# A change to a kernel

A Trainium2 kernel in raw Bass. Each change is traced through the code before it is run; then its result is given, and at the end why.

## The inputs

From the reference program:

~~~python
kernel_name = 'mk_dlrm_tower_d1_rec_r8_2c91ea'
~~~

The reference program's inputs, by name, type and shape:

~~~text
dense_ctx: float32 [1024, 16]
ids: int32 [1024, 32]
tbl_0: float32 [1250, 16]
tbl_1: float32 [125000, 16]
tbl_2: float32 [1000, 16]
tbl_3: float32 [125000, 16]
tbl_4: float32 [1000, 16]
tbl_5: float32 [12500, 16]
tbl_6: float32 [1250, 16]
tbl_7: float32 [1000, 16]
tbl_8: float32 [1000, 16]
tbl_9: float32 [125000, 16]
tbl_10: float32 [1000, 16]
tbl_11: float32 [1000, 16]
tbl_12: float32 [1250, 16]
tbl_13: float32 [125000, 16]
tbl_14: float32 [1000, 16]
tbl_15: float32 [12500, 16]
tbl_16: float32 [125000, 16]
tbl_17: float32 [1000, 16]
tbl_18: float32 [1250, 16]
tbl_19: float32 [125000, 16]
tbl_20: float32 [12500, 16]
tbl_21: float32 [1000, 16]
tbl_22: float32 [1250, 16]
tbl_23: float32 [12500, 16]
tbl_24: float32 [12500, 16]
tbl_25: float32 [125000, 16]
tbl_26: float32 [1000, 16]
tbl_27: float32 [1000, 16]
tbl_28: float32 [1000, 16]
tbl_29: float32 [1250, 16]
tbl_30: float32 [12500, 16]
tbl_31: float32 [12500, 16]
W_top1: float32 [208, 512]
b_top1: float32 [512]
W_top2: float32 [512, 256]
b_top2: float32 [256]
W_top3: float32 [256, 1]
L0_rec_W0: float32 [32, 32, 64]
L0_rec_W1: float32 [32, 64, 64]
L0_rec_W2: float32 [32, 64, 64]
~~~

## The kernel

This version passes the check below. Lines that stand in the diff are not repeated here, as marked.

~~~python
import concourse.bass as bass
from concourse import mybir
from contextlib import ExitStack
def cin_tower_kernel(nc, dense_ctx, ids, tables, w_top1, b_top1, w_top2, b_top2, w_top3,
                     w_cin0, w_cin1, w_cin2, y_out):
    fp32, bf16, i32 = mybir.dt.float32, mybir.dt.bfloat16, mybir.dt.int32
    ALU, ACT = mybir.AluOpType, mybir.ActivationFunctionType
    P = 128
    BATCH, FIELDS = ids.shape
    EMB = tables[0].shape[1]
    HID = w_cin1.shape[2]
    CTX = dense_ctx.shape[1]
    TOP1, TOP2 = w_top1.shape[1], w_top2.shape[1]
    BT = P
    TILES = BATCH // BT
    PAR = 2
    HALF = 512
    N = 2 * HALF
    DQ = HALF // BT
    ND = N // BT
    PARTS = 3
    SK = PARTS * FIELDS
    ROWS = FIELDS * HID // P
    ROTS = 5
# ... lines 25 to 52 stand in the diff
        eng.wait_ge(sem, value)
    with ExitStack() as ctx:
        def sb(name, shape, dt=fp32):
            return ctx.enter_context(nc.sbuf_tensor(name, shape, dt))
# ... lines 57 to 63 stand in the diff
        t1b = sb("t1b", [HID + CTX, TOP1])
        t2 = sb("t2", [P, TOP1 // P, TOP2])
        t3 = sb("t3", [P, TOP2 // P])
        b1 = sb("b1", [P, TOP1 // P])
        b2 = sb("b2", [P, TOP2 // P])
        ident = sb("ident", [P, P])
# ... lines 70 to 104 stand in the diff
        s_top = sem("s_top")
        s_idx = sem("s_idx")
        s_dense = sem("s_dense")
        s_ident0 = sem("s_ident0")
        s_ident = sem("s_ident")
        s_const = sem("s_const")
        s_sel = sem("s_sel")
        s_w0sum = sem("s_w0sum")
        s_gather = sem("s_gather")
        s_split = sem("s_split")
        s_add = [sem(f"s_add{n}") for n in range(1, 4)]
        s_parts = sem("s_parts")
# ... lines 117 to 122 stand in the diff
        s_x3 = sem("s_x3")
        s_sum1 = sem("s_sum1")
        s_sum2 = sem("s_sum2")
        s_sum3 = sem("s_sum3")
        s_tower = sem("s_tower")
        s_act = sem("s_act")
        s_y = sem("s_y")
        block = ctx.enter_context(nc.Block())
        @block.sync
        def _(sp):
            def load_tile(i):
                if not (isinstance(i, int) and i == 0):
                    sp.wait_ge(s_gather, i * FIELDS * 16)
                sp.dma_start(idx[:, :], ids[bass.ts(i, BT), :]).then_inc(s_idx, 16)
            def load_dense(i):
                if not (isinstance(i, int) and i == 0):
                    sp.wait_ge(s_tower, (i - 1) * 4 + 1)
                sp.dma_start(dense[:, :], dense_ctx[bass.ts(i, BT), :]).then_inc(s_dense, 16)
            def store(i):
# ... lines 142 to 148 stand in the diff
            load_dense(0)
            sp.dma_start(w1[:, :, :], w_cin1.rearrange("m h k -> (m h) k").rearrange("(t p) k -> p t k", p=P)).then_inc(s_w12, 16)
            sp.dma_start(w2[:, :, :], w_cin2.rearrange("m h k -> (m h) k").rearrange("(t p) k -> p t k", p=P)).then_inc(s_w12, 16)
            sp.wait_ge(s_wide, 64)
            for q in range(RQ):
                at = slice(q * FIELDS, (q + 1) * FIELDS)
                sp.dma_start(w0[at, :, :], bass.AP(w0_wide.tensor, q * HID, [
                    [(2 * FIELDS + 1) * HID, FIELDS], [RQ * HID, ROTS], [1, HID]])).then_inc(s_w0, 16)
                sp.dma_start(w0_mirror[at, :, :], bass.AP(w0_tall.tensor, q * FIELDS * HID, [
                    [(FIELDS + 1) * HID, FIELDS], [RQ * FIELDS * HID, ROTS], [1, HID]])).then_inc(s_w0, 16)
            sp.dma_start(t1a[:, :], w_top1[0:P, :]).then_inc(s_top, 16)
            sp.dma_start(t1b[:, :], w_top1[P:, :]).then_inc(s_top, 16)
            sp.dma_start(t2[:, :, :], w_top2.rearrange("(t p) n -> p t n", p=P)).then_inc(s_top, 16)
            sp.dma_start(t3[:, :], w_top3.rearrange("(t p) o -> p (t o)", p=P),
                         allow_slow_non_contiguous=True).then_inc(s_top, 16)
            sp.dma_start(b1[:, :], b_top1.rearrange("(t p) -> p t", p=P),
                         allow_slow_non_contiguous=True).then_inc(s_top, 16)
# ... lines 166 to 177 stand in the diff
            nc.gpsimd.memset(zero[:, :], 0.0).then_inc(s_ident0, 1)
            zeros = zero[:, :].to_broadcast([P, FIELDS * EMB])
            nc.gpsimd.memset(ident[:, :], 0.0).then_inc(s_ident0, 1)
            pool.wait_ge(s_ident0, 2)
            nc.gpsimd.affine_select(out=ident[:, :], in_=ident[:, :], compare_op=ALU.not_equal, fill=1.0,
                                    base=0, pattern=[[-1, P]], channel_multiplier=1).then_inc(s_ident, 1)
            def gather(i):
                pool.drain()
                for f in range(FIELDS):
                    pool.indirect_dma_start(
                        out=emb[:, f * EMB:(f + 1) * EMB], out_offset=None, in_=tables[f],
                        in_offset=bass.IndirectOffsetOnAxis(ap=idx[:, f:f + 1], axis=0)).then_inc(s_gather, 16)
            def split(i):
                pool.drain()
                nc.gpsimd.tensor_tensor(parts[:, 0, :], emb[:, :], zeros, ALU.add).then_inc(s_split, 1)
                pool.wait_ge(s_split, i * 3 + 1)
                nc.gpsimd.tensor_tensor(rest[:, :], emb[:, :], parts[:, 0, :], ALU.subtract).then_inc(s_split, 1)
                pool.wait_ge(s_split, i * 3 + 2)
                nc.gpsimd.tensor_tensor(parts[:, 1, :], rest[:, :], zeros, ALU.add).then_inc(s_split, 1)
                pool.wait_ge(s_split, i * 3 + 3)
                nc.gpsimd.tensor_tensor(parts[:, 2, :], rest[:, :], parts[:, 1, :], ALU.subtract).then_inc(s_parts, 1)
            def sum_d(x, lo, layer, i, par, out, done):
# ... lines 200 to 206 stand in the diff
                pool.wait_ge(add, base + 2)
                a, b = t[r, HALF:HALF + BT], t[r, HALF + BT:HALF + q]
                if par == 0:
                    nc.gpsimd.tensor_tensor(half_sum[r, layer, :], a, b, ALU.add).then_inc(done, 1)
                else:
                    nc.gpsimd.tensor_tensor(t[r, 0:BT], a, b, ALU.add).then_inc(add, 1)
                    pool.wait_ge(add, base + 3)
                    nc.gpsimd.tensor_tensor(out, t[r, 0:BT], half_sum[r, layer, :], ALU.add).then_inc(done, 1)
            def sum1(i, par, *also):
                pool.drain()
# ... lines 217 to 223 stand in the diff
                    pool.wait_ge(sem_, value)
                pool.wait_ge(s_x2, i * PAR + par + 1)
                sum_d(x2, HID, 1, i, par, za[HID:P, :], s_sum2)
            def sum3(i, par, *also):
                pool.drain()
                for sem_, value in also:
# ... lines 230 to 259 stand in the diff
            dve.wait_ge(s_ident, 1)
            nc.vector.tensor_copy(ident_h[:, :], ident[:, :])
            nc.vector.tensor_tensor(fold[:, :], ident[0:SK, 0:FIELDS], ident[0:SK, FIELDS:2 * FIELDS],
                                    ALU.add).then_inc(s_const, 1)
            dve.wait_ge(s_const, 1)
            for c in range(2):
# ... lines 266 to 340 stand in the diff
                if stage == 1:
                    pe.wait_ge(s_sum1, (i + 1) * PAR)
                    pe.wait_ge(s_sum2, (i + 1) * PAR)
                    pe.wait_ge(s_sum3, (i + 1) * PAR)
                    for m in range(TOP1 // P):
                        cols = slice(m * P, (m + 1) * P)
                        nc.tensor.matmul(tower[:, cols], t1a[:, cols], za[:, :], start=True, stop=False)
                        mm = nc.tensor.matmul(tower[:, cols], t1b[:, cols], zb[:, :], start=False, stop=True)
                if stage == 2:
                    for m in range(TOP2 // P):
                        cols = slice(m * P, (m + 1) * P)
                        for k in range(TOP1 // P):
                            mm = nc.tensor.matmul(tower[:, cols], t2[:, k, cols], h1[:, k, :],
                                                  start=(k == 0), stop=(k == TOP1 // P - 1))
                if stage == 3:
                    for k in range(TOP2 // P):
                        mm = nc.tensor.matmul(tower[0:1, 0:BT], t3[:, k:k + 1], h2[:, k, :],
                                              start=(k == 0), stop=(k == TOP2 // P - 1))
# ... lines 359 to 403 stand in the diff
                period(i, 0)
                period(i, 1)
            period(TILES - 1, 0)
            period(TILES - 1, 1, last=True)
            for stage in range(4):
# ... lines 409 to 444 stand in the diff
                    act.wait_ge(s_sum3, p)
                for c in range(2):
                    done = nc.scalar.activation(x3[:, c * HALF:(c + 1) * HALF], acc2[c * HID:(c + 1) * HID, :], ACT.Relu)
                done.then_inc(s_x3, 1)
            def tower_step(i, stage):
                act.wait_ge(s_tower, i * 4 + stage + 1)
                if stage == 0:
                    done = nc.scalar.activation(zb[HID:HID + CTX, :], tower[0:CTX, 0:BT], ACT.Copy)
                if stage == 1:
                    for m in range(TOP1 // P):
                        done = nc.scalar.activation(h1[:, m, :], tower[:, m * P:(m + 1) * P], ACT.Relu, bias=b1[:, m:m + 1])
                if stage == 2:
                    for m in range(TOP2 // P):
                        done = nc.scalar.activation(h2[:, m, :], tower[:, m * P:(m + 1) * P], ACT.Relu, bias=b2[:, m:m + 1])
                if stage == 3:
                    done = nc.scalar.activation(yv[:, :], tower[0:1, 0:BT], ACT.Copy)
# ... lines 461 to 487 stand in the diff
            with act.Fori(1, TILES - 1) as i:
                period(i, 0)
                period(i, 1)
            period(TILES - 1, 0)
            period(TILES - 1, 1, last=True)
            relu3(TILES * PAR - 1, last=True)
            for stage in range(4):
                tower_step(TILES - 1, stage)
def kernel(**inputs):
    import numpy as np
    import concourse.bacc as bacc
    from concourse.bass_utils import run_bass_kernel_spmd
    nc = bacc.Bacc("TRN2", target_bir_lowering=False, num_devices=1)
    arrays, aps = {}, {}
    for name, value in inputs.items():
        a = np.ascontiguousarray(value)
        arrays[f"in_{name}"] = a
        aps[name] = nc.dram_tensor(f"in_{name}", a.shape, mybir.dt.from_np(a.dtype), kind="ExternalInput").ap()
    batch, fields = inputs["ids"].shape
    y = nc.dram_tensor("out_y", (batch, 1), mybir.dt.float32, kind="ExternalOutput").ap()
    cin_tower_kernel(nc, aps["dense_ctx"], aps["ids"], [aps[f"tbl_{f}"] for f in range(fields)],
                     aps["W_top1"], aps["b_top1"], aps["W_top2"], aps["b_top2"], aps["W_top3"],
                     aps["L0_rec_W0"], aps["L0_rec_W1"], aps["L0_rec_W2"], y)
    return run_bass_kernel_spmd(nc, [arrays], core_ids=[0]).results[0]["out_y"]
~~~

## The check

Each version is built for the chip and then run in the instruction-level simulator with its race detector on. The run must end, and the outputs must be finite and agree with the reference within bounds. A version can fail by a data race, a semaphore race, a deadlock, NaN or inf, wrong values, a read of memory that it has not written, or a refusal by the build. The simulator fills memory that was never written with NaN and refuses most reads of bytes that still belong to an earlier tile.

## Change 1, to the kernel above

~~~diff
--- before.py
+++ after.py
@@ -25,28 +25,51 @@
     RQ = P // FIELDS
     NROT = ROTS * RQ
     SYM = FIELDS - NROT
-    A0, B0, C0 = 0, ROWS, ROWS + ROTS
-    STEPS = 2 * ROWS + ROTS
+    DMA_ROWS = 12
+    GROUP = 4
+    GROUPS = DMA_ROWS // GROUP
+    AHEAD = 4
+    N0, C0 = ROWS - AHEAD, ROWS
+    STEPS = 2 * ROWS
     RING = 4
-    EARLY = 11
     JOBS = [[] for _ in range(STEPS)]
-    for k in range(ROWS - EARLY):
-        JOBS[A0 + k].append(("row", EARLY + k))
-    JOBS[A0 + 6].append(("stack", 0))
-    for k in range(1 + ROTS):
-        JOBS[A0 + 8 + k].append(("rot", k))
-    for t in range(EARLY):
-        JOBS[C0 + (3 * t) // 2].append(("row", t))
-    PER_PERIOD = ROWS + 1 + 1 + ROTS
-    FIRST_JOBS = [("stack", 0)] + [("rot", k) for k in range(1 + ROTS)] + [("row", t) for t in range(EARLY)]
-    TOWER_AT = {7: 0, 17: 1, 20: 2, 23: 3}
+    for t in range(DMA_ROWS, ROWS):
+        at = C0 + t + 2
+        JOBS[at % STEPS].append(("row", t, 1 if at < STEPS else 0))
+    JOBS[C0 + 1].append(("stack", 0, 2))
+    JOBS[C0 + 3].append(("field", 0, 2))
+    for k in range(ROTS):
+        JOBS[C0 + 4 + 2 * k].append(("rot", k, 2))
+    SUM0_AT = {s: s for s in range(ROTS)}
+    PROLOGUE = [("stack", 0, 0), ("field", 0, 0)] + [("rot", k, 0) for k in range(ROTS)]
+    LATER = [("row", t, 0) for t in range(DMA_ROWS, ROWS) if C0 + t + 2 < STEPS]
+    FIRST_JOBS = [list(x) for x in JOBS]
+    FIRST_JOBS[1].append(("stack", 0, 1))
+    FIRST_JOBS[2].append(("field", 0, 1))
+    for k in range(ROTS):
+        FIRST_JOBS[3 + k].append(("rot", k, 1))
+    FIRST_SUM0_AT = {5 + k: k for k in range(ROTS)}
+    TOWER_AT = {9: 0, 12: 1, 15: 2, 18: 3}
+    PERIODS = TILES * PAR
+    def jobs_of(p, s):
+        found = FIRST_JOBS[s] if p == 0 else JOBS[s]
+        return [(kind, k, up) for kind, k, up in found if p is None or p + up < PERIODS]
+    NUMBER = {}
+    for kind, k, p in PROLOGUE + LATER:
+        NUMBER[kind, k, p] = len(NUMBER)
+    for p in range(PERIODS):
+        for s in range(STEPS):
+            for kind, k, up in jobs_of(p, s):
+                NUMBER[kind, k, p + up] = len(NUMBER)
+    PER_PERIOD = sum(len(x) for x in JOBS)
+    def job_no(kind, k, p):
+        return NUMBER[kind, k, p] if isinstance(p, int) else NUMBER[kind, k, 4] + (p - 4) * PER_PERIOD
+    def job_buffer(kind, k, par, p):
+        return job_no(kind, k, p if isinstance(p, int) else 4 + par) % 2
     def step_no(p, s, last=False):
-        return p * STEPS + ROTS + s - (ROTS if last and s >= C0 else 0)
-    def job_no(p, j):
-        return p * PER_PERIOD + len(FIRST_JOBS) + j
-    STACK_JOB, ROT_JOB, ROW_JOB = ROWS - EARLY, ROWS - EARLY + 1, ROWS - EARLY + 2 + ROTS
-    def row_job(p, t):
-        return job_no(p - 1, ROW_JOB + t) if t < EARLY else job_no(p, t - EARLY)
+        return p * STEPS + AHEAD + s - (AHEAD if last and s >= C0 else 0)
+    def slot(par, t):
+        return par * DMA_ROWS + t if t < DMA_ROWS else DMA_ROWS + t
     def wait_for(eng, sem, value):
         if isinstance(value, int) and value <= 0:
             return
@@ -57,7 +80,6 @@
         def sem(name):
             return ctx.enter_context(nc.semaphore(name))
         w0 = sb("w0", [P, ROTS, HID])
-        w0_mirror = sb("w0_mirror", [P, ROTS, HID])
         w1 = sb("w1", [P, ROWS, HID])
         w2 = sb("w2", [P, ROWS, HID])
         t1a = sb("t1a", [P, TOP1])
@@ -70,35 +92,39 @@
         ident_h = sb("ident_h", [P, P], bf16)
         fold = sb("fold", [SK, FIELDS])
         unit = sb("unit", [SK, 2 * FIELDS], bf16)
-        sel_row = sb("sel_row", [SK, ROWS, P], bf16)
-        sel_rot = sb("sel_rot", [SK, 1 + ROTS, P], bf16)
+        sel_row = sb("sel_row", [SK, ROWS - DMA_ROWS, P], bf16)
+        sel_rot = sb("sel_rot", [SK, ROTS, P], bf16)
+        row_col = sb("row_col", [FIELDS, 2, HID])
         idx = sb("idx", [P, FIELDS], i32)
         emb = sb("emb", [P, FIELDS * EMB])
         zero = sb("zero", [P, 1])
-        rest = sb("rest", [P, FIELDS * EMB])
         parts = sb("parts", [P, PARTS, FIELDS * EMB], bf16)
         dense = sb("dense", [P, CTX])
-        stack = sb("stack", [SK, N], bf16)
-        rows = sb("rows", [P, ROWS, N])
-        rots = sb("rots", [P, 1 + ROTS, N])
-        prod = sb("prod", [P, RING + 1, N])
-        x1 = sb("x1", [P, N])
+        stack = [sb(f"stack{n}", [SK, N], bf16) for n in range(2)]
+        x3_field = sb("x3_field", [HID + FIELDS, N])
+        x3, field = x3_field[0:HID, :], x3_field[HID:HID + FIELDS, :]
+        rows = sb("rows", [P, DMA_ROWS + ROWS, N])
+        squares = sb("squares", [P, ROTS, N])
+        prod = sb("prod", [P, RING, N])
+        x1 = [sb(f"x1{n}", [P, N]) for n in "ab"]
         x2 = sb("x2", [P, N])
-        x3 = sb("x3", [HID, N])
-        tmp = [sb(f"tmp{n}", [P, HALF + HALF // 2]) for n in range(1, 4)]
+        tmp = sb("tmp", [P, HALF + HALF // 2])
+        rest = tmp[:, 0:FIELDS * EMB]
         half_sum = sb("half_sum", [P, 3, BT])
         za = sb("za", [P, BT])
         zb = sb("zb", [HID + CTX, BT])
         h1 = sb("h1", [P, TOP1 // P, BT])
+        w0_mirror = h1[:, :, :].rearrange("p m b -> p (m b)")[:, 0:ROTS * HID].rearrange("p (t k) -> p t k", k=HID)
         h2 = sb("h2", [P, TOP2 // P, BT])
         yv = sb("yv", [1, BT])
         spread = [ctx.enter_context(nc.psum_tensor(f"spread{i}", [P, N], fp32)) for i in range(2)]
         acc0 = ctx.enter_context(nc.psum_tensor("acc0", [P, HALF], fp32))
-        acc1 = ctx.enter_context(nc.psum_tensor("acc1", [P, HALF], fp32))
+        acc1 = [ctx.enter_context(nc.psum_tensor(f"acc1{n}", [P, HALF], fp32)) for n in "ab"]
         acc2 = ctx.enter_context(nc.psum_tensor("acc2", [P, HALF], fp32))
-        tower = ctx.enter_context(nc.psum_tensor("tower", [P, HALF], fp32))
+        tower = acc0
         w0_wide = nc.dram_tensor("w0_wide", [FIELDS, 2 * FIELDS, HID], fp32, kind="Internal").ap()
         w0_tall = nc.dram_tensor("w0_tall", [2 * FIELDS, FIELDS, HID], fp32, kind="Internal").ap()
+        field_dram = nc.dram_tensor("field_dram", [2, FIELDS, N], fp32, kind="Internal").ap()
         s_wide = sem("s_wide")
         s_w0 = sem("s_w0")
         s_w12 = sem("s_w12")
@@ -117,6 +143,10 @@
         s_spread = sem("s_spread")
         s_copied = sem("s_copied")
         s_prod = sem("s_prod")
+        s_field = sem("s_field")
+        s_rows = [sem(f"s_rows{g}") for g in range(GROUPS)]
+        s_sum0 = sem("s_sum0")
+        s_w0loads = sem("s_w0loads")
         s_used = sem("s_used")
         s_x1 = sem("s_x1")
         s_x2 = sem("s_x2")
@@ -142,7 +172,27 @@
                 sp.wait_ge(s_act, (i + 1) * 4)
                 sp.dma_start(y_out[bass.ts(i, BT), :].rearrange("b o -> o b"), yv[:, :]).then_inc(s_y, 16)
                 sp.wait_ge(s_y, (i + 1) * 16)
+            def field_out(p, par):
+                sp.wait_ge(s_copied, job_no("field", 0, p) + 1)
+                if not (isinstance(p, int) and p < 2):
+                    for g in range(GROUPS):
+                        sp.wait_ge(s_rows[g], (p - 1) * 32)
+                sp.dma_start(field_dram[par, :, :], field[:, :]).then_inc(s_field, 16)
+                sp.wait_ge(s_field, (p + 1) * 16)
+            def rows_in(p, par):
+                for g in range(GROUPS):
+                    if not (isinstance(p, int) and p < 2):
+                        sp.wait_ge(s_prod, step_no(p - 2, C0 + g * GROUP + GROUP - 1) + 1)
+                    first = slot(par, g * GROUP)
+                    for c in range(2):
+                        src = bass.AP(field_dram.tensor, (par * FIELDS + 2 * g * GROUP + c) * N,
+                                      [[0, HID], [2 * N, GROUP], [1, N]])
+                        sp.dma_start(rows[c * HID:(c + 1) * HID, first:first + GROUP, :], src).then_inc(s_rows[g], 16)
             load_tile(0)
+            sp.dma_start(prod[0:FIELDS, 0:2, :].rearrange("a x y -> a (x y)"),
+                         w_cin0.rearrange("a b k -> a (b k)")).then_inc(s_w0loads, 16)
+            sp.dma_start(prod[0:FIELDS, 2:4, :].rearrange("b x y -> b (x y)").rearrange("b (a k) -> b a k", k=HID),
+                         w_cin0.rearrange("a b k -> b a k")).then_inc(s_w0loads, 16)
             for c in range(2):
                 sp.dma_start(w0_wide[:, c * FIELDS:(c + 1) * FIELDS, :], w_cin0).then_inc(s_wide, 16)
                 sp.dma_start(w0_tall[c * FIELDS:(c + 1) * FIELDS, :, :], w_cin0).then_inc(s_wide, 16)
@@ -166,12 +216,28 @@
             sp.dma_start(b2[:, :], b_top2.rearrange("(t p) -> p t", p=P),
                          allow_slow_non_contiguous=True).then_inc(s_top, 16)
             load_tile(1)
-            with sp.Fori(1, TILES - 1) as i:
-                load_tile(i + 1)
-                store(i - 1)
-                load_dense(i)
-            store(TILES - 2)
-            load_dense(TILES - 1)
+            for p in range(2):
+                field_out(p, p)
+                rows_in(p, p)
+            def turn(i, ids_too=True, first=False, last=False):
+                if ids_too and not first:
+                    load_tile(i + 2)
+                if not last:
+                    field_out(i * PAR + 2, 0)
+                    rows_in(i * PAR + 2, 0)
+                if first:
+                    load_tile(2)
+                else:
+                    store(i - 1)
+                    load_dense(i)
+                if not last:
+                    field_out(i * PAR + 3, 1)
+                    rows_in(i * PAR + 3, 1)
+            turn(0, first=True)
+            with sp.Fori(1, TILES - 2) as i:
+                turn(i)
+            turn(TILES - 2, ids_too=False)
+            turn(TILES - 1, ids_too=False, last=True)
             store(TILES - 1)
         @block.gpsimd
         def _(pool):
@@ -200,7 +266,7 @@
                 r = slice(lo, lo + HID)
                 q = HALF // 2
                 add, base = s_add[layer], i * 5 + 2 * par
-                t = tmp[layer]
+                t = tmp
                 nc.gpsimd.tensor_tensor(t[r, 0:HALF], x[r, 0:HALF], x[r, HALF:N], ALU.add).then_inc(add, 1)
                 pool.wait_ge(add, base + 1)
                 nc.gpsimd.tensor_tensor(t[r, HALF:HALF + q], t[r, 0:q], t[r, q:HALF], ALU.add).then_inc(add, 1)
@@ -217,7 +283,7 @@
                 for sem_, value in also:
                     pool.wait_ge(sem_, value)
                 pool.wait_ge(s_x1, i * PAR + par + 1)
-                sum_d(x1, 0, 0, i, par, za[0:HID, :], s_sum1)
+                sum_d(x1[par], 0, 0, i, par, za[0:HID, :], s_sum1)
             def sum2(i, par, *also):
                 pool.drain()
                 for sem_, value in also:
@@ -230,30 +296,32 @@
                     pool.wait_ge(sem_, value)
                 pool.wait_ge(s_x3, i * PAR + par + 1)
                 sum_d(x3, 0, 2, i, par, zb[0:HID, :], s_sum3)
-            def turn(i, first=False, last=False):
+            def turn(i, more=True, first=False):
                 if not first:
                     sum3(i - 1, 1)
-                if last:
-                    sum1(i, 0)
+                sum1(i, 0)
+                sum2(i, 0)
+                sum3(i, 0)
+                if more:
+                    sum1(i, 1, (s_idx, (i + 3) * 16))
+                    gather(i + 2)
+                    sum2(i, 1, (s_gather, (i + 3) * FIELDS * 16))
+                    split(i + 2)
                 else:
-                    sum1(i, 0, (s_idx, (i + 2) * 16))
-                if not last:
-                    gather(i + 1)
-                    sum2(i, 0, (s_gather, (i + 2) * FIELDS * 16))
-                    split(i + 1)
-                else:
-                    sum2(i, 0)
-                sum3(i, 0)
-                sum1(i, 1)
-                sum2(i, 1)
-            pool.wait_ge(s_idx, 16)
-            gather(0)
-            pool.wait_ge(s_gather, FIELDS * 16)
-            split(0)
+                    sum1(i, 1)
+                    sum2(i, 1)
+            for i in range(2):
+                pool.wait_ge(s_idx, (i + 1) * 16)
+                gather(i)
+                pool.wait_ge(s_gather, (i + 1) * FIELDS * 16)
+                if i == 1:
+                    pool.wait_ge(s_spread, job_no("stack", 0, 1) + 1)
+                split(i)
             turn(0, first=True)
-            with pool.Fori(1, TILES - 1) as i:
+            with pool.Fori(1, TILES - 2) as i:
                 turn(i)
-            turn(TILES - 1, last=True)
+            turn(TILES - 2, more=False)
+            turn(TILES - 1, more=False)
             sum3(TILES - 1, 1)
         @block.vector
         def _(dve):
@@ -266,75 +334,98 @@
                 nc.vector.tensor_tensor(unit[:, c * FIELDS:(c + 1) * FIELDS], fold[:, :],
                                         ident[0:SK, 2 * FIELDS:3 * FIELDS], ALU.add).then_inc(s_const, 1)
             dve.wait_ge(s_const, 3)
-            nc.vector.tensor_copy(sel_rot[:, 0, :].rearrange("p (q m) -> p q m", q=RQ),
-                                  unit[:, 0:FIELDS].unsqueeze(1).to_broadcast([SK, RQ, FIELDS]))
             for j in range(NROT):
-                nc.vector.tensor_copy(sel_rot[:, 1 + j // RQ, (j % RQ) * FIELDS:(j % RQ + 1) * FIELDS],
-                                      unit[:, j:j + FIELDS])
+                nc.vector.tensor_tensor(sel_rot[:, j // RQ, (j % RQ) * FIELDS:(j % RQ + 1) * FIELDS],
+                                        unit[:, 0:FIELDS], unit[:, j:j + FIELDS], ALU.add)
             nc.vector.tensor_copy(sel_row[:, :, :].rearrange("p t (c h) -> p (t c) h", h=HID),
-                                  unit[:, 0:FIELDS].unsqueeze(2).to_broadcast([SK, FIELDS, HID])).then_inc(s_sel, 1)
+                                  unit[:, 2 * DMA_ROWS:FIELDS].unsqueeze(2)
+                                  .to_broadcast([SK, FIELDS - 2 * DMA_ROWS, HID])).then_inc(s_sel, 1)
             dve.wait_ge(s_w0, 2 * RQ * 16)
             for q in range(RQ):
                 at = slice(q * FIELDS, (q + 1) * FIELDS)
                 ts = [t for t in range(ROTS) if 1 <= t * RQ + q <= SYM]
                 span = slice(ts[0], ts[-1] + 1)
                 last = nc.vector.tensor_tensor(w0[at, span, :], w0[at, span, :], w0_mirror[at, span, :], ALU.add)
-            last.then_inc(s_w0sum, 1)
-            def pairs(p, k, n):
-                dve.wait_ge(s_copied, job_no(p - 1, ROT_JOB + 1 + k) + 1)
-                if k < RING:
-                    wait_for(dve, s_used, n - RING + 1)
-                nc.vector.tensor_tensor(prod[:, k, :], rots[:, 0, :], rots[:, 1 + k, :], ALU.mult).then_inc(s_prod, 1)
-            def outer(p, t, x, n, back=RING):
-                dve.wait_ge(s_copied, row_job(p, t) + 1)
-                wait_for(dve, s_used, n - back + 1)
-                nc.vector.tensor_tensor(prod[:, t % RING, :], rows[:, t, :], x[:, :], ALU.mult).then_inc(s_prod, 1)
-            def period(p, last=False):
-                dve.wait_ge(s_x1, p + 1)
+            last.then_inc(s_const, 1)
+            dve.wait_ge(s_w0loads, 32)
+            for c in range(2):
+                nc.vector.tensor_reduce(row_col[:, c, :], prod[0:FIELDS, 2 * c:2 * c + 2, :]
+                                        .rearrange("a x y -> a (x y)").rearrange("a (b k) -> a k b", k=HID),
+                                        mybir.AxisListType.X, ALU.add).then_inc(s_const, 1)
+            dve.wait_ge(s_const, 6)
+            nc.vector.tensor_scalar(w0[:, :, :], w0[:, :, :], 0.5, None, ALU.mult).then_inc(s_const, 1)
+            nc.vector.tensor_tensor(row_col[:, 0, :], row_col[:, 0, :], row_col[:, 1, :], ALU.add).then_inc(s_const, 1)
+            dve.wait_ge(s_const, 8)
+            nc.vector.scalar_tensor_tensor(out=w0[0:FIELDS, 0, :], in0=row_col[:, 0, :], scalar=-0.125,
+                                           in1=w0[0:FIELDS, 0, :], op0=ALU.mult, op1=ALU.add).then_inc(s_w0sum, 1)
+            def outer(p, par, layer, t, n):
+                if layer == 1 and t >= DMA_ROWS:
+                    dve.wait_ge(s_copied, job_no("row", t, p) + 1)
+                if layer == 1 and t < DMA_ROWS and t % GROUP == 0:
+                    dve.wait_ge(s_rows[t // GROUP], (p + 1) * 32)
+                if layer == 1 and t == 0:
+                    dve.wait_ge(s_x1, p + 1)
+                if layer == 2 and t == 0:
+                    dve.wait_ge(s_x2, p + 1)
+                wait_for(dve, s_used, n - RING + 1)
+                nc.vector.tensor_tensor(prod[:, t % RING, :], rows[:, slot(par, t), :],
+                                        x1[par][:, :] if layer == 1 else x2[:, :], ALU.mult).then_inc(s_prod, 1)
+            def period(i, par, last=False):
+                p = i * PAR + par
+                for t in range(AHEAD, ROWS):
+                    outer(p, par, 1, t, step_no(p, t - AHEAD))
+                if not last:
+                    for t in range(AHEAD):
+                        outer(p + 1, 1 - par, 1, t, step_no(p, N0 + t))
                 for t in range(ROWS):
-                    outer(p, t, x1, step_no(p, A0 + t))
-                if not last:
-                    for k in range(ROTS):
-                        pairs(p + 1, k, step_no(p, B0 + k))
-                dve.wait_ge(s_x2, p + 1)
-                for t in range(ROWS):
-                    outer(p, t, x2, step_no(p, C0 + t, last), RING + (t < RING and not last))
-            for k in range(ROTS):
-                pairs(0, k, k)
-            period(0)
-            period(1)
+                    outer(p, par, 2, t, step_no(p, C0 + t, last))
+            for t in range(AHEAD):
+                outer(0, 0, 1, t, t)
+            period(0, 0)
+            period(0, 1)
             with dve.Fori(1, TILES - 1) as i:
-                period(i * PAR)
-                period(i * PAR + 1)
-            period(TILES * PAR - 2)
-            period(TILES * PAR - 1, last=True)
+                period(i, 0)
+                period(i, 1)
+            period(TILES - 1, 0)
+            period(TILES - 1, 1, last=True)
         @block.tensor
         def _(pe):
-            def spread_job(kind, k, n, buf, par):
-                wait_for(pe, s_copied, n if (kind, k) == ("rot", 0) else n - 1)
-                out = spread[buf]
+            def job(kind, k, p, par):
+                n = job_no(kind, k, p)
+                wait_for(pe, s_copied, job_no("stack", 0, p) + 1 if kind == "field" else n - 1)
+                out = spread[job_buffer(kind, k, par, p)]
                 if kind == "stack":
                     lhs = parts[:, :, :].rearrange("b s (m d) -> b s m d", d=EMB)
                     for d in range(ND):
                         last = nc.tensor.matmul(out[0:SK, d * BT:(d + 1) * BT], lhs[:, :, :, par * ND + d],
                                                 ident_h[:, :], start=True, stop=True)
                 else:
-                    sel = sel_row if kind == "row" else sel_rot
+                    if kind == "row":
+                        sel = sel_row[:, k - DMA_ROWS, :]
+                    else:
+                        sel = unit[:, 0:FIELDS] if kind == "field" else sel_rot[:, k, :]
+                    m = FIELDS if kind == "field" else P
                     for c in range(2):
                         cols = slice(c * HALF, (c + 1) * HALF)
-                        last = nc.tensor.matmul(out[:, cols], sel[:, k, :], stack[:, cols], start=True, stop=True)
+                        last = nc.tensor.matmul(out[0:m, cols], sel, stack[par][:, cols], start=True, stop=True)
                 last.then_inc(s_spread, 1)
-            def contract(acc, w, buf, n, first, last):
+            def contract(acc, w, operand, first, last):
+                for c in range(2):
+                    mm = nc.tensor.matmul(acc[c * HID:(c + 1) * HID, :], w, operand[:, c * HALF:(c + 1) * HALF],
+                                          start=first, stop=last)
+                return mm
+            def layer0(k, p):
+                pe.wait_ge(s_copied, job_no("rot", k, p) + 1)
+                mm = contract(acc0, w0[:, k, :], squares[:, k, :], k == 0, k == ROTS - 1)
+                if k == ROTS - 1:
+                    mm.then_inc(s_sum0, 1)
+            def outer(w, t, acc, n):
                 pe.wait_ge(s_prod, n + 1)
-                for c in range(2):
-                    mm = nc.tensor.matmul(acc[c * HID:(c + 1) * HID, :], w, prod[:, buf, c * HALF:(c + 1) * HALF],
-                                          start=first, stop=last)
-                mm.then_inc(s_used, 1)
-            def layer0(k, n):
-                contract(acc0, w0[:, k, :], k, n, k == 0, k == ROTS - 1)
+                contract(acc, w[:, t, :], prod[:, t % RING, :], t == 0, t == ROWS - 1).then_inc(s_used, 1)
             def tower_step(i, stage):
                 if stage == 0:
                     pe.wait_ge(s_dense, (i + 1) * 16)
+                    wait_for(pe, s_x1, min((i + 1) * PAR + 2, PERIODS) if isinstance(i, int) else (i + 1) * PAR + 2)
                     mm = nc.tensor.matmul(tower[0:CTX, 0:BT], dense[:, :], ident[:, :], start=True, stop=True)
                 else:
                     pe.wait_ge(s_act, i * 4 + stage)
@@ -359,45 +450,44 @@
                 mm.then_inc(s_tower, 1)
             def period(i, par, first=False, last=False):
                 p = i * PAR + par
-                j = 0
                 for s in range(STEPS):
-                    n = step_no(p, s, last)
-                    if s < B0:
-                        if s == A0:
+                    if s < N0:
+                        outer(w1, s + AHEAD, acc1[par], step_no(p, s))
+                    elif s < C0:
+                        if s == N0:
                             wait_for(pe, s_x2, p)
-                        contract(acc1, w1[:, s, :], s % RING, n, s == 0, s == ROWS - 1)
-                    elif s < C0:
                         if not last:
-                            if s == B0:
-                                pe.wait_ge(s_x1, p + 1)
-                            layer0(s - B0, n)
+                            outer(w1, s - N0, acc1[1 - par], step_no(p, s))
                     else:
                         if s == C0:
                             wait_for(pe, s_x3, p)
-                        contract(acc2, w2[:, s - C0, :], (s - C0) % RING, n, s == C0, s == STEPS - 1)
-                    for kind, k in JOBS[s]:
-                        now = s < ROWS - EARLY
-                        if last and not now:
-                            continue
-                        if kind == "stack" and par == 1:
+                        outer(w2, s - C0, acc2, step_no(p, s, last))
+                    for kind, k, up in jobs_of(p if isinstance(p, int) else None, s):
+                        if kind == "stack" and par == 0:
                             pe.wait_ge(s_parts, i + 2)
-                        spread_job(kind, k, job_no(p, j), (PER_PERIOD * par + j) % 2, par if now else 1 - par)
-                        j += 1
+                        job(kind, k, p + up, (par + up) % 2)
+                    k = (FIRST_SUM0_AT if first else SUM0_AT).get(s)
+                    if k is not None and not last:
+                        if k == 0:
+                            pe.wait_ge(s_x1, p + 1)
+                            if par == 1 and not first and not (isinstance(i, int) and i == 0):
+                                pe.wait_ge(s_act, i * 4)
+                        layer0(k, p + 1)
                     if par == 0 and not first and s in TOWER_AT:
                         tower_step(i - 1, TOWER_AT[s])
             pe.wait_ge(s_sel, 1)
             pe.wait_ge(s_parts, 1)
-            for n in range(3):
-                spread_job(*FIRST_JOBS[n], n, n % 2, 0)
+            for kind, k, p in PROLOGUE:
+                job(kind, k, p, p)
             pe.wait_ge(s_w0sum, 1)
             for k in range(ROTS):
-                if k + 1 < ROTS:
-                    spread_job(*FIRST_JOBS[3 + k], 3 + k, (3 + k) % 2, 0)
-                layer0(k, k)
-            for n in range(2 + ROTS, len(FIRST_JOBS)):
-                spread_job(*FIRST_JOBS[n], n, n % 2, 0)
+                layer0(k, 0)
+            for kind, k, p in LATER:
+                job(kind, k, p, p)
             pe.wait_ge(s_w12, 32)
             pe.wait_ge(s_top, 6 * 16)
+            for t in range(AHEAD):
+                outer(w1, t, acc1[0], t)
             period(0, 0, first=True)
             period(0, 1)
             with pe.Fori(1, TILES - 1) as i:
@@ -409,36 +499,42 @@
                 tower_step(TILES - 1, stage)
         @block.scalar
         def _(act):
-            def copy_job(kind, k, n, buf, p):
+            def job(kind, k, p, par):
+                n = job_no(kind, k, p)
+                got = spread[job_buffer(kind, k, par, p)]
                 act.wait_ge(s_spread, n + 1)
                 if kind == "stack":
-                    nc.scalar.activation(stack[:, :], spread[buf][0:SK, :], ACT.Copy).then_inc(s_copied, 1)
+                    done = nc.scalar.activation(stack[par][:, :], got[0:SK, :], ACT.Copy)
+                elif kind == "field":
+                    if not (isinstance(p, int) and p == 0):
+                        act.wait_ge(s_field, p * 16)
+                    done = nc.scalar.activation(field[:, :], got[0:FIELDS, :], ACT.Copy)
                 elif kind == "rot":
-                    if not (isinstance(p, int) and p == 0):
-                        wait_for(act, s_prod, ROTS if isinstance(p, int) and p == 1 else step_no(p - 2, B0 + ROTS - 1) + 1)
-                    nc.scalar.activation(rots[:, k, :], spread[buf][:, :], ACT.Copy).then_inc(s_copied, 1)
+                    wait_for(act, s_sum0, p)
+                    done = nc.scalar.activation(squares[:, k, :], got[:, :], ACT.Square)
                 else:
                     if not (isinstance(p, int) and p == 0):
                         act.wait_ge(s_prod, step_no(p - 1, C0 + k) + 1)
-                    nc.scalar.activation(rows[:, k, :], spread[buf][:, :], ACT.Copy).then_inc(s_copied, 1)
+                    done = nc.scalar.activation(rows[:, slot(par, k), :], got[:, :], ACT.Copy)
+                done.then_inc(s_copied, 1)
             def relu_twice(x, acc, done):
                 for c in range(2):
                     for h in range(2):
                         last = nc.scalar.activation(x[h * HID:(h + 1) * HID, c * HALF:(c + 1) * HALF],
                                                     acc[c * HID:(c + 1) * HID, :], ACT.Relu)
                 last.then_inc(done, 1)
-            def relu1(p, n):
-                act.wait_ge(s_used, n + 1)
-                if not (isinstance(p, int) and p == 0):
-                    act.wait_ge(s_prod, step_no(p - 1, A0 + ROWS - 1) + 1)
-                    act.wait_ge(s_sum1, p)
-                relu_twice(x1, acc0, s_x1)
-            def relu2(p):
-                act.wait_ge(s_used, step_no(p, A0 + ROWS - 1) + 1)
+            def relu1(p, par):
+                act.wait_ge(s_sum0, p + 1)
+                if not (isinstance(p, int) and p < 2):
+                    act.wait_ge(s_prod, step_no(p - 2, N0 - 1) + 1)
+                    act.wait_ge(s_sum1, p - 1)
+                relu_twice(x1[par], acc0, s_x1)
+            def relu2(p, par):
+                act.wait_ge(s_used, step_no(p, N0 - 1) + 1)
                 if not (isinstance(p, int) and p == 0):
                     act.wait_ge(s_prod, step_no(p - 1, STEPS - 1) + 1)
                     act.wait_ge(s_sum2, p)
-                relu_twice(x2, acc1, s_x2)
+                relu_twice(x2, acc1[par], s_x2)
             def relu3(p, last=False):
                 act.wait_ge(s_used, step_no(p, STEPS - 1, last) + 1)
                 if not (isinstance(p, int) and p == 0):
@@ -461,27 +557,23 @@
                 done.then_inc(s_act, 1)
             def period(i, par, first=False, last=False):
                 p = i * PAR + par
-                j = 0
+                sum0_at = FIRST_SUM0_AT if first else SUM0_AT
                 for s in range(STEPS):
                     if s == 0 and not first:
                         relu3(p - 1)
-                    if s == B0 - 1:
-                        relu2(p)
-                    if s == C0 - 1 and not last:
-                        relu1(p + 1, step_no(p, s))
-                    for kind, k in JOBS[s]:
-                        now = s < ROWS - EARLY
-                        if last and not now:
-                            continue
-                        copy_job(kind, k, job_no(p, j), (PER_PERIOD * par + j) % 2, p if now else p + 1)
-                        j += 1
+                    if s == N0 - 1:
+                        relu2(p, par)
+                    for kind, k, up in jobs_of(p if isinstance(p, int) else None, s):
+                        job(kind, k, p + up, (par + up) % 2)
+                    if sum0_at.get(s) == ROTS - 1 and not last:
+                        relu1(p + 1, 1 - par)
                     if par == 0 and not first and s in TOWER_AT:
                         tower_step(i - 1, TOWER_AT[s])
-            for n in range(2 + ROTS):
-                copy_job(*FIRST_JOBS[n], n, n % 2, 0)
-            relu1(0, ROTS - 1)
-            for n in range(2 + ROTS, len(FIRST_JOBS)):
-                copy_job(*FIRST_JOBS[n], n, n % 2, 0)
+            for kind, k, p in PROLOGUE:
+                job(kind, k, p, p)
+            relu1(0, 0)
+            for kind, k, p in LATER:
+                job(kind, k, p, p)
             act.wait_ge(s_top, 6 * 16)
             period(0, 0, first=True)
             period(0, 1)
~~~

### Trace

1. The diff, in order.
 - Constants: steps, job lists, job numbers and slots are rebuilt. `STEPS = 2 * ROWS`, `AHEAD = 4`, `DMA_ROWS = 12`, and the stack job moves to `JOBS[C0 + 1]` with distance 2.
 - SBUF: `w0_mirror` becomes a view of `h1`, and `rest` a view of the single `tmp`. `stack` and `x1` are doubled, `x3` and `field` share one tensor, `rows` grows to 28 slots, `squares` replaces `rots`, and `prod` drops to 4 slots.
 - PSUM: `acc1` is doubled and `tower = acc0`.
 - DRAM and semaphores: `field_dram`, `s_field`, `s_rows[g]`, `s_sum0`, `s_w0loads`.
 - SP: `field_out`, `rows_in`, loads into `prod`, new turns.
 - Pool: tiles are prefetched two ahead, with a new position for `split`.
 - DVE: new selectors, weight correction, and a product order without layer 0.
 - PE and ACT: `job`, `layer0`, tower on `acc0`, squares.

2. Sizes. The partition slices `q * FIELDS` and the two 64-row halves fit FIELDS=32, HID=64, ROWS=16, RQ=4, so N0=12, C0=16, STEPS=32. `slot` gives 0..11, 12..23 and 24..27, which is the 28 slots of `rows`. `sel_row` has 4 rows, and `unit[:, 24:32]` spread over 64 gives 512 columns, which matches. PSUM is 4 banks of `spread`, 1 of `acc0`, 2 of `acc1` and 1 of `acc2`, so 8 banks of 8. `w0_mirror` needs 320 columns of `h1`, which has 512 with TOP1=512.

3. Is the squares algebra right? Half the weight times `(x_m + x_{m+j})²` gives the product plus `0.5*W*(x_m² + x_{m+j}²)`. Summed over all pairs, the excess on `x_m²` is half of row sum plus column sum. Rotation 0 holds `(2x_m)²`, so the correction is −0.5/4 = −0.125, which is the `scalar=-0.125` on `w0[0:FIELDS, 0, :]`. `s_const` reaches 3, then 4 (mirror), 6 (reductions) and 8, as the waits say. This closes.

4. Is the `prod` ring right? `step_no(p, s)` is 32p+4+s. The preamble is n=0..3, layer 1 is n=4..15, the next period's first rows are n=16..19, and layer 2 is n=20..35. The slot `t % RING` equals n mod 4 throughout, and `wait_for(dve, s_used, n - RING + 1)` waits for the fourth product back. In the last period four steps vanish and `step_no` subtracts 4. Closed. `x1[par]` is rewritten after `step_no(p - 2, N0 - 1) + 1` products and `s_sum1 >= p - 1`, the last readers of period p−2. Closed.

5. Do the job buffers agree between PE and ACT? There are 4 rows, 1 stack, 1 field and 5 rots per period, so 11. Two periods give 22, which is even, so `job_buffer` with `4 + par` keeps parity inside the loop. Each job waits for `s_copied >= n - 1`, the previous user of that buffer. Closed.

6. Does `s_rows[g]` separate periods? `rows_in(1)` follows the copy of field 1, which PE issues at step 2 of period 0 after product n=6. By then DVE has passed its waits on groups 0 and 1 only. DVE's wait `s_rows[2] >= 32` comes at t=8. No `s_rows` wait on SP holds `rows_in(1)` group 2 until both DMAs of period 0 group 2 have landed: `field_out(1)` skips it for p<2. The Trainium skill's DMA page says completion is not FIFO per issuing engine, and that two in-flight DMAs sharing one semaphore can satisfy a wait early. This is a possible semaphore weakness. Whether the detector takes one queue's increments as ordered cannot be read off the code.

7. Who protects `parts` from being overwritten? Pool writes it in `split`, whose only own guard is `pool.drain()`, a wait on Pool itself. PE reads it in the stack job through `lhs = parts[...]`. Tile i+1 is read by stack(2i+2) and stack(2i+3).
 - `JOBS[C0 + 1].append(("stack", 0, 2))` places stack(2i+3) at step 17 of period 2i+1.
 - Pool's turn i runs `sum1(i, 1, ...)`, `gather(i + 2)`, `sum2(i, 1, (s_gather, ...))`, then `split(i + 2)`, which overwrites tile i+1.

8. First trip, i=0. `split(2)` must follow stack(3), at period 1 step 17. `sum2(0, 1)` waits for `s_x2 >= 2`, set by `relu2(1, 1)`. ACT issues that at step N0−1=11 once `s_used` passes `step_no(1, 11) + 1` = 48. PE is then only past step 11, and stack(3) comes six steps later. Do other waits help? `s_gather >= 3 * FIELDS * 16` depends on `load_tile(2)`, which SP issues after `field_out(2)` and `rows_in(2)`. The last of those waits for period 0's products up to `step_no(0, 27) + 1`, so it says nothing of period 1 step 17. `sum1` waits for `s_x1 >= 2`, which is earlier still. The chain never reaches stack(3).

9. Is there a wait on `s_spread` for it? Pool has one, `pool.wait_ge(s_spread, job_no("stack", 0, 1) + 1)`, under `if i == 1` in the preamble. It guards split(1) against stack(1) and nothing later. In `period`, PE's side waits `s_parts` only when `par == 0`, and that orders a write before a read, not a read before the next write. The last trip of Pool's loop, i=5, repeats this: split(7) follows relu2(11) at step 11 of period 11, while stack(13) is read at step 17.

10. Did the old order hide this? There the stack for period 2i+1 came at step 6 of period 2i, and `split(i + 1)` followed `sum2(i, 0)`, after relu2 at step `B0 - 1`=15. The old read was therefore ordered before the write through `s_used` and `s_x2`. The move to step 17 removes that ordering. Timing does not rescue it: six products at fp32 1× over 1024 columns take several microseconds, and Pool's four adds over at most 512 columns are shorter, so the overwrite can even land first.

11. Remaining places. `field` is rewritten after `s_field >= p * 16`. `rest` and `tmp` are used by Pool alone, with drains between functions. The preamble does not deadlock, since stack(1) needs no sum from Pool. The tower on `acc0` waits for `s_x1`, and `layer0` waits for `s_act` before reuse.

12. Weighing. The unordered write of `parts` by `split(i + 2)` against PE's read in stack(2i+3) is certain from the printed lines and repeats for nearly every tile. The shared `s_rows` semaphore lies earlier in time, but its report depends on how one queue's completions are modelled. The forecast is a data race on `parts`, with a semaphore race as the second possibility.

Verdict before the run: it fails with a data race (chance of passing: 6 in 100).

### Result

The version deadlocked.

~~~text
DeadlockException: Deadlock detected!
simulate(): machine quiescent with 8 timeline(s) still parked — deadlock:
  Core 0: PE waits for PL, PL waits for PE.
  The program has branches, so an instruction said to be still to come may never run.
  Core 0: PE is stuck at I-1709 (EventSemaphore, just before kernel.py:400): s_parts (Sem116) is 1 and must be >= 2. PL I-514 (TensorTensor, kernel.py:264) would add 1, but comes 4 instructions after I-507, where PL is stuck; 2 more instructions would add to it.
  Core 0: PL is stuck at I-507 (Drain, just before kernel.py:258): s_spread (Sem117) is 11 and must be >= 12. PE I-1717 (Matmult, kernel.py:400) would add 1, but comes 8 instructions after I-1709, where PE is stuck; 54 more instructions would add to it.
  Core 0: SP is stuck at I-89 (DMACopy, kernel.py:180): s_copied (Sem118) is 11 and must be >= 13. ACT I-2898 (Activation, kernel.py:507) would add 1, but ACT is stuck at it; 54 more instructions would add to it.
  Core 0: ACT is stuck at I-2898 (Activation, kernel.py:507): s_spread (Sem117) is 11 and must be >= 12. PE I-1717 (Matmult, kernel.py:400) would add 1, but comes 8 instructions after I-1709, where PE is stuck; 54 more instructions would add to it.
  Core 0: DVE is stuck at I-1042 (TensorTensor, kernel.py:371): s_used (Sem126) is 6 and must be >= 7. PE I-1720 (Matmult, kernel.py:414) would add 1, but comes 10 instructions after I-1709, where PE is stuck; 185 more instructions would add to it.
~~~

## Trying a fix

PE stops with `s_parts` at 1 of 2, Pool with `s_spread` at 11 of 12. Seven `PROLOGUE` jobs, two `LATER` rows and rows 14 and 15 make 11; job 11 is stack(1), placed by `FIRST_JOBS[1].append(("stack", 0, 1))`. PE asks `i + 2` for every stack at `par == 0`, yet stack(1) reads tile 0. Split(1) waits for that stack: a cycle. Only distance 2 reads tile i+1, so the repair limits the wait to it. Pool's wait must stay, since it protects `parts`. The same guard is missing before `split(i + 2)`, against stack(2i+3) (steps 7 and 8). For `s_rows` (step 6), as a precaution: `field_out` must wait for all `p * 32` earlier increments.

~~~diff
--- before.py
+++ after.py
@@ -175,7 +175,7 @@
             def field_out(p, par):
                 sp.wait_ge(s_copied, job_no("field", 0, p) + 1)
-                if not (isinstance(p, int) and p < 2):
+                if not (isinstance(p, int) and p == 0):
                     for g in range(GROUPS):
-                        sp.wait_ge(s_rows[g], (p - 1) * 32)
+                        sp.wait_ge(s_rows[g], p * 32)
                 sp.dma_start(field_dram[par, :, :], field[:, :]).then_inc(s_field, 16)
                 sp.wait_ge(s_field, (p + 1) * 16)
@@ -307,4 +307,5 @@
                     gather(i + 2)
                     sum2(i, 1, (s_gather, (i + 3) * FIELDS * 16))
+                    pool.wait_ge(s_spread, job_no("stack", 0, i * PAR + 3) + 1)
                     split(i + 2)
                 else:
@@ -464,5 +465,5 @@
                         outer(w2, s - C0, acc2, step_no(p, s, last))
                     for kind, k, up in jobs_of(p if isinstance(p, int) else None, s):
-                        if kind == "stack" and par == 0:
+                        if kind == "stack" and par == 0 and up == 2:
                             pe.wait_ge(s_parts, i + 2)
                         job(kind, k, p + up, (par + up) % 2)
~~~

Stack(1) now runs on tile 0 and releases split(1), which stack(2) awaits. The new Pool wait is met at period 2i+1, step 17; of Pool's work PE needs only what comes before that wait (earlier sums, the gather and split of tile i+1) to get there, so no cycle closes. SP's wait concerns only DMAs it already issued. Job numbers are 29 for stack(3), 40 for stack(4), then 11 more each. The remaining risk is a fault in parts that the deadlock never let run. Chance of passing: 80 in 100.

The patched version passed the check.

The run confirms that the cycle is gone and that no fault follows it in the simulator; no chip ran it. The patch cures it. The Pool and `s_rows` hunks were never tested alone. "`field_out` must wait for all `p * 32`" is too strong: waiting before each reissue in `rows_in` would also order that semaphore, beside the old field wait. The choice gives up overlap of a field store with the previous row loads.

## Why change 1 failed

The rule comes from the code: neither engine can issue past its own wait, so two waits deadlock when the increment that each awaits comes behind the other. A read may wait for more than the tile that it reads, but not for a write that itself waits for that read.

Before the change, stack jobs served the next period. The PE wait stood under `par == 1`, where that period begins tile i+1. Stack(1) ran in period 0 without it, and Pool waited for no stack. The new distances moved the wait to `par == 0`, where the first period also holds a job of distance 1.

A chip would hang as well, since the code's two semaphore waits close the cycle.

The trace in hindsight. Step 11 went wrong: "The preamble does not deadlock, since stack(1) needs no sum from Pool." It needed no sum, but it was given a wait. Step 9 had quoted both halves, the `s_spread` wait under `if i == 1` and the PE wait on `s_parts` for `par == 0`, but never put i=0 and the extra `FIRST_JOBS` stack into the latter. That was visible in print.

The race of steps 7 to 9 stands on the code, but was not shown by a run, because the deadlock came first; so the forecast of step 12, a data race, was wrong. The patched version orders the write with a wait before `split(i + 2)`.

For `s_rows` (step 6), no `s_rows` wait on SP took in the previous period's loads of groups 1 and 2, in later periods too. The Trainium skill's DMA page warns of two in-flight DMAs filling one semaphore. The patched version makes SP see all earlier increments first. Whether the simulator would have reported the race on `parts` was not tested.

To carry over. When a change adds special first-period jobs to a shared job list, evaluate every wait keyed on period parity for those jobs too, with the first-trip numbers, and follow the awaited increment back through its own waits.
